# A change to a kernel

A Trainium2 kernel in raw Bass. Each change is traced through the code before it is run; then its result is given, and at the end why.

## The inputs

From the reference program:

~~~python
kernel_name = 'mk_xattn_seq_d4_seqx_r4_14c2b4'
~~~

The reference program's inputs, by name, type and shape:

~~~text
x: float32 [8, 256, 512]
ctx_2048: float32 [8, 256, 512]
mask_BxS2_ik0: int32 [8, 256]
L0_xattn_ln1_w: float32 [512]
L0_xattn_ln1_b: float32 [512]
L0_xattn_ln2_w: float32 [512]
L0_xattn_ln2_b: float32 [512]
L0_xattn_maa_x: float32 [512]
L0_xattn_maa_w1: float32 [512, 160]
L0_xattn_maa_w2: float32 [5, 32, 512]
L0_xattn_maa_stack: float32 [1, 5, 512]
L0_xattn_time_decay: float32 [512]
L0_xattn_td_w1: float32 [512, 64]
L0_xattn_td_w2: float32 [64, 512]
L0_xattn_u: float32 [32, 16, 1]
L0_xattn_Wr: float32 [512, 512]
L0_xattn_Wk: float32 [512, 512]
L0_xattn_Wv: float32 [512, 512]
L0_xattn_Wg: float32 [512, 512]
L0_xattn_Wo: float32 [512, 512]
L0_xattn_gn_w: float32 [512]
L0_xattn_gn_b: float32 [512]
L0_xattn_ffn_maa_k: float32 [512]
L0_xattn_ffn_maa_r: float32 [512]
L0_xattn_Wfk: float32 [512, 512]
L0_xattn_Wfr: float32 [512, 512]
L0_xattn_Wfv: float32 [512, 512]
L1_xattn_q_w: float32 [512, 512]
L1_xattn_q_b: float32 [512]
L1_xattn_kv_w: float32 [512, 1024]
L1_xattn_kv_b: float32 [1024]
L1_xattn_out_w: float32 [512, 512]
L1_xattn_out_b: float32 [512]
L1_xattn_postnorm_w: float32 [512]
L1_xattn_mlp_w1: float32 [512, 2048]
L1_xattn_mlp_b1: float32 [2048]
L1_xattn_mlp_w2: float32 [2048, 512]
L1_xattn_mlp_b2: float32 [512]
L2_xattn_ln1_w: float32 [512]
L2_xattn_ln1_b: float32 [512]
L2_xattn_ln2_w: float32 [512]
L2_xattn_ln2_b: float32 [512]
L2_xattn_maa_x: float32 [512]
L2_xattn_maa_w1: float32 [512, 160]
L2_xattn_maa_w2: float32 [5, 32, 512]
L2_xattn_maa_stack: float32 [5, 512]
L2_xattn_time_decay: float32 [512]
L2_xattn_decay_w1: float32 [512, 64]
L2_xattn_decay_w2: float32 [64, 512]
L2_xattn_faaaa: float32 [32, 16]
L2_xattn_Wr: float32 [512, 512]
L2_xattn_Wk: float32 [512, 512]
L2_xattn_Wv: float32 [512, 512]
L2_xattn_Wg: float32 [512, 512]
L2_xattn_Wo: float32 [512, 512]
L2_xattn_gn_w: float32 [512]
L2_xattn_gn_b: float32 [512]
L2_xattn_ffn_maa_k: float32 [512]
L2_xattn_ffn_maa_r: float32 [512]
L2_xattn_ffn_Wk: float32 [512, 512]
L2_xattn_ffn_Wr: float32 [512, 512]
L2_xattn_ffn_Wv: float32 [512, 512]
L3_xattn_w_q: float32 [512, 512]
L3_xattn_w_k: float32 [512, 512]
L3_xattn_w_v: float32 [512, 512]
L3_xattn_w_o: float32 [512, 512]
L3_xattn_alpha: float32 []
~~~

## The kernel

This version passes the check below. Parts that the changes do not touch are left out, as marked.

~~~python
import numpy as np
from contextlib import ExitStack
from dataclasses import dataclass
import concourse.bass as bass
from concourse import mybir
F32 = mybir.dt.float32
F32R = mybir.dt.float32r
I32 = mybir.dt.int32
ALU = mybir.AluOpType
ACT = mybir.ActivationFunctionType
AX = mybir.AxisListType.X
P = 128
E = 512
NC = E // P
B = 8
T = 256
TT = T // P
S = 16
HT = P // S
DM = 32
DD = 64
NG = 16
EPS = 1e-5
(LN1W, LN1B, MAAX, DECAY, BONUS, GNW, GNB, LN2W, LN2B, FMK, FMR) = range(11)
NPAR = 11
JOBS = (A_XK, G_PG, D_XT, A_PK, C_OT, D_FR, A_XV, D_FK, A_XW, A_PV, C_GNT, D_FV, A_XR, A_PD1, C_WO, A_PD2, A_PR,
        A_XG, F_XT, A_CF, F_W1) = range(21)
NJ = len(JOBS)
(E_XT, E_FR, E_FK, E_FV) = EARLY = tuple(range(21, 25))
KIND = {E_XT: D_XT, E_FR: D_FR, E_FK: D_FK, E_FV: D_FV}
LAST_JOBS = (G_PG, D_XT, C_OT, D_FR, C_GNT, C_WO, D_FK, D_FV, E_XT, E_FK, E_FR)
END_JOBS = (C_OT, D_FV, C_GNT, C_WO, E_XT, E_FK, E_FR, E_FV)
BUFFER = {A_XK: 0, G_PG: 1, D_XT: 0, A_PK: 1, C_OT: 0, D_FR: 1, A_XV: 0, D_FK: 1, A_XW: 0, A_PV: 1, C_GNT: 0, D_FV: 1,
          A_XR: 0, A_PD1: 1, C_WO: 0, A_PD2: 1, A_PR: 0, A_XG: 1, F_XT: 0, A_CF: 1, F_W1: 0}
LAST_BUFFER = {G_PG: 1, D_XT: 0, C_OT: 1, D_FR: 0, C_GNT: 1, C_WO: 1, D_FK: 0, D_FV: 1, E_XT: 0, E_FK: 1, E_FR: 0}
END_BUFFER = {D_FV: 1, C_OT: 0, C_GNT: 0, C_WO: 0, E_XT: 1, E_FK: 0, E_FR: 1, E_FV: 0}
BEHIND = {**{j: 2 for j in (D_XT, D_FR, D_FK, D_FV)}, **{j: 1 for j in (C_OT, C_GNT, C_WO)}, G_PG: 0,
          **{j: -1 for j in (A_XK, A_PK, A_XV, A_XW, A_PV, A_XR, A_PD1, A_PD2, A_PR, A_XG, A_CF)},
          **{j: -2 for j in (F_XT, F_W1)}, **{j: 1 for j in EARLY}}
EVACUATED = {A_XK: ("shift_mixed", 5, 1), G_PG: ("g", 1, 1), D_XT: ("mix2", 10, 10), A_PK: ("k", 1, 1),
             C_OT: ("gn_scaled", 1, 1), D_FR: ("gate2", 1, 1), A_XV: ("shift_mixed", 5, 2), D_FK: ("relu", 1, 1),
             A_XW: ("shift_mixed", 5, 3), A_PV: ("v", 1, 1), C_GNT: ("gated", 1, 1), D_FV: ("x_new", 1, 1),
             A_XR: ("shift_mixed", 5, 4), A_PD1: ("tanh_d", 4, 4), C_WO: ("x_mid", 1, 1), A_PD2: ("ew", 1, 1),
             A_PR: ("ruk", 1, 1), A_XG: ("shift_mixed", 5, 5), F_XT: ("mix0", 4, 4), A_CF: ("uv", 1, 1),
             F_W1: ("tanh1", 8, 8), E_XT: ("mix2", 10, 10), E_FR: ("gate2", 1, 1), E_FK: ("relu", 1, 1),
             E_FV: ("x_new", 1, 1)}
TURN = {A_XK: 0, A_XV: 1, A_XW: 2, A_XR: 3, A_XG: 4}
FIELD = {A_XK: 0, A_XV: 2, A_XW: 1, A_XR: 3, A_XG: 4}
FIELDS = (0, 2, 1, 3)
(V_LN2, V_NORM2, V_LN1, V_ROOT, V_SCALE, V_READ_O, GUEST) = range(100, 107)
PE_SLOTS = [[A_XK, G_PG], [D_XT, A_PK, C_OT], [], [D_FR], [A_XV], [D_FK], [A_XW], [A_PV, C_GNT], [],
            [D_FV, A_XR, A_PD1, C_WO], [], [A_PD2], [A_PR, A_XG], [F_XT, A_CF], [], [F_W1]]
ACT_SLOTS = [[], [G_PG, D_XT], [A_PK, C_OT], [D_FR], [], [D_FK], [], [A_PV, C_GNT], [], [], [A_PD1], [A_PD2],
             [A_PR, V_NORM2], [V_LN1], [F_XT], [F_W1]]
DVE_SLOTS = [[A_XK], [G_PG, D_XT], [], [V_ROOT, C_OT], [A_XV], [], [A_XW], [], [C_GNT], [D_FV, A_XR],
             [V_LN1, C_WO, V_LN2], [], [], [A_PR, A_XG], [F_XT], [A_CF]]
POOL_SLOTS = [[A_XK], [], [], [], [A_XV], [], [A_XW], [], [], [], [A_XR, V_LN2], [V_LN1], [], [A_XG], [], []]
PE_LAST = [[G_PG], [D_XT], [C_OT], [], [D_FR], [C_GNT], [C_WO, D_FK], [], [], [D_FV], [E_XT], [], [E_FK], [E_FR],
           [], []]
ACT_LAST = [[], [G_PG, D_XT], [C_OT], [], [D_FR], [C_GNT], [], [], [D_FK, V_NORM2], [], [], [E_XT], [], [E_FK],
            [E_FR], []]
DVE_LAST = [[], [G_PG], [D_XT], [V_ROOT, C_OT], [], [], [C_GNT], [], [C_WO], [V_LN2], [D_FV], [], [E_XT], [], [], []]
POOL_LAST = [[], [], [], [], [], [], [], [], [V_LN2], [], [], [], [], [], [], []]
PE_END = ([C_OT, D_FV, C_GNT, GUEST, C_WO, GUEST, GUEST, E_XT, GUEST, GUEST, E_FK, E_FR, E_FV, GUEST, GUEST, GUEST],
          [C_OT, D_FV, C_GNT, GUEST, C_WO, GUEST, E_XT, GUEST, GUEST, E_FK, E_FR, E_FV])
ACT_END = ([C_OT, C_GNT, GUEST, GUEST, V_NORM2, GUEST, E_XT, GUEST, GUEST, E_FK, E_FR, GUEST, GUEST, GUEST],
           [C_OT, C_GNT, GUEST, GUEST, V_NORM2, E_XT, GUEST, GUEST, E_FK, E_FR])
DVE_END = [V_ROOT, C_OT, D_FV, C_GNT, C_WO, V_LN2, E_XT, E_FV]
POOL_END = [V_LN2]
R_ON_POOL = (2, 4, 8, 9, 13, 14)
LAG = 2
# ... lines 72 to 84 stand in the diff
ROOT_STEPS = 2 + 3 * NEWTON
def up_to(n, per, k):
    return n * per + k
def wait(eng, sem, value):
    if not (isinstance(value, int) and value <= 0):
        eng.wait_ge(sem, value)
def wait_apart(eng, s, sem, value):
    if not (isinstance(value, int) and value <= 0):
        eng.wait_ge(sem, value)
        eng.nop().then_inc(s["parted"], 1)
def in_step(t, j):
    if j in EARLY:
        return t == B or t == B - 1 and j != E_FV
    if j in KIND.values() and j != D_FV:
        return 2 <= t < B
    return 0 <= t - BEHIND[j] < B and not (j == D_FV and t > B)
def order(t):
    return {B - 1: LAST_JOBS, B: END_JOBS}.get(t, JOBS)
def buffer(t, j):
    return {B - 1: LAST_BUFFER, B: END_BUFFER}.get(t, BUFFER).get(j)
def slots(st, g, table, last, end):
    if st.first_t == B:
        return end if g == LAG else []
    return (last if st.first_t == B - 1 else table)[g]
@dataclass
class Piece:
    t: int
    slot: int
    product: int
    made: int
    out: int = 0
    streamed: bool = False
    kind: int = 0
    batch: int = 0
    q: int = 0
    gw: int = 0
    home: str = ""
    load: int = 0
    weights: int = 0
    next_weights: tuple = ()
    next_batch: int = -1
def context_sem(home):
    return "guest_ctx" if home == "gc" else "guest_ctx" + home[-1]
def all_pieces():
    layers, made, out, gw, loads, weights = [], 0, 0, 0, dict(gc=0, e0=0, e1=0, xin0=0, xin1=0), 0
    for layer in range(2):
# ... lines 131 to 137 stand in the diff
                if product > 0:
                    listed.append(Piece(t, g, sum(p.product >= 0 for p in listed), made))
                else:
                    per = 4 if streamed else 2
                    u, batch = unit + i // per, (unit + i // per) // 2
                    home = CONTEXT_IN[layer].get(batch, "gc")
                    sem = context_sem(home)
# ... lines 145 to 155 stand in the diff
            here = [n for n in after if n.home == p.home]
            stream = [n for n in after if n.streamed]
            if here and here[0].batch != p.batch:
                p.next_batch = here[0].batch
            if p.streamed and stream:
                p.next_weights = (stream[0].kind, stream[0].q)
        layers.append(listed)
    return layers
PIECES = all_pieces()
class Step:
    def __init__(self, layer, t, u=None):
        self.first_t, self.layer = t, layer
        self.t = tt = t if u is None else u * 2 + t
        self.parity = t % 2
        self.u = 0 if u is None else u
        self.wkv = 0 <= t < B
        self.mid, self.end = 0 <= t - 1 < B, 0 <= t - 2 < B
        self.ahead, self.first = 0 <= t + 1 < B, 0 <= t + 2 < B
        made = sum(in_step(i, j) for i in range(-2, t) for j in (*JOBS, *EARLY)) + layer * B * NJ
        self.jobs = made if u is None else u * (2 * NJ) + made
    def n(self, behind):
        return self.t + (B * self.layer - behind)
    def pieces(self, slot=None):
        return [p for p in PIECES[self.layer] if p.t == self.first_t and slot in (None, p.slot)]
    def at(self, value, per):
        return value if isinstance(self.u, int) else self.u * per + value
    def job(self, j):
        jobs = order(self.first_t)
        return self.jobs + sum(in_step(self.first_t, i) for i in jobs[:jobs.index(j) + 1])
    def last_user(self, j):
        at = buffer(self.first_t, j)
        for back in range(3):
            jobs = order(self.first_t - back)
            for i in reversed(jobs[:jobs.index(j)] if back == 0 else jobs):
                if buffer(self.first_t - back, i) == at and in_step(self.first_t - back, i):
                    return i, back
        return None, 0
def pipeline(eng, layer, body):
    for t in (-2, -1, 0, 1):
        body(Step(layer, t))
    with eng.Fori(0, 2) as u:
        body(Step(layer, 2, u))
        body(Step(layer, 3, u))
    for t in (6, 7, 8):
        body(Step(layer, t))
def rwkv_layer(nc, layer, k, sems, w, x_src, x_dst, v_rows, guest=None, products=None):
    ident, stT, s0, red, centre, same = (k[n] for n in ("ident", "stT", "s0", "red", "centre", "same"))
    tag = f"r{layer}_"
    with ExitStack() as ctx:
        def sb(name, shape, dt=F32):
            return ctx.enter_context(nc.sbuf_tensor(tag + name, shape, dt))
        wr, wk, wv, wg, wo = (sb(n, [P, NC, E]) for n in ("wr", "wk", "wv", "wg", "wo"))
        wfk, wfr, wfv = (sb(n, [P, NC, E]) for n in ("wfk", "wfr", "wfv"))
        w1 = sb("w1", [P, NC, 5 * DM])
        td1 = sb("td1", [P, NC, DD])
        w2 = sb("w2", [P, 6, E // 2])
        par = sb("par", [P, NPAR, NC])
        derived = sb("derived", [P, 4, NC])
        corner = sb("corner", [P, 2, B, NC])
        decay = [sb(f"decay{i}", [P, NC, T + 1]) for i in range(2)]
        kT = [sb(f"kT{i}", [P, NC, T]) for i in range(2)]
        rT = [sb(f"rT{i}", [P, NC, T]) for i in range(2)]
        gT = [sb(f"gT{i}", [P, NC, T]) for i in range(2)]
        uv = [sb(f"uv{i}", [P, NC, T]) for i in range(2)]
        xr = [sb(f"xr{i}", [P, TT, E]) for i in range(2)]
        oP = sb("oP", [P, NC, T])
        ring = [sb(f"ring{i}", [P, 4, T]) for i in range(RING)]
        xin = [sb(f"xin{i}", [P, 1024]) for i in range(2)]
        sx, m0, m1, vb = (sb(n, [P, 1024]) for n in ("sx", "m0", "m1", "vb"))
        ext = sb("ext", [P, NC, T + 1])
        c0, c1, e0, e1 = (sb(n, [P, 1024]) for n in ("c0", "c1", "e0", "e1"))
        th = sb("th", [P, 6, T])
        sameu = sb("sameu", [P, NC, P])
        of_decay, of_gate = slice(0, DD), slice(DD, DD + DM)
        small = sb("small", [P, 336])
        gc, gw, gs = sb("gc", [P, NC, T]), sb("gw", [P, NC, P]), sb("gs", [P, T])
        norms = {w: (small[:, o:o + 12].rearrange("p (a b) -> p a b", a=2),
                     small[:, o + 16:o + 20].rearrange("p (a b) -> p a b", a=2),
                     small[:, o + 24:o + 26], small[:, o + 28:o + 30], small[:, o + 20:o + 22])
                 for w, o in (("1", 0), ("2", 32))}
        hvar = small[:, 64:128]
        hve = small[:, 128:192]
        hrs = small[:, 192:256]
        nhalf = k["nhalf"]
        def cm(x):
            return x[:, :].rearrange("p (c t) -> p c t", c=NC)
        def tm(x):
            return x[:, :].rearrange("p (s e) -> p s e", s=TT)
        D = k["D"]
        dcm = [d[:, :, :].rearrange("p b (c t) -> p (b c) t", t=T) for d in D]
        O, r_now = k["O"][0][:, 0:T], k["O"][1][:, 0:T]
        wrep, guest_bank = k["V"]
        pieces_here = PIECES[layer]
        if products:
            held = [(wo, wfr), (wfk, wfv)]
            product_out = [x[:, :].rearrange("p (o n) -> p o n", n=E) for x in (c0, c1, e0, e1)]
        context = dict(e0=cm(e0), e1=cm(e1), xin0=cm(xin[0]), xin1=cm(xin[1]), gc=gc[:, :, :])
        first_streamed = [p for p in pieces_here if p.streamed][0]
        def guest_weights(p):
            return ((wfk, wfv) if p.t < 2 else (wk, wv))[p.kind]
        def guest_stage(p):
            if p.streamed:
                return gs[:, :]
            return xr[1][:, p.out % 2, :] if p.t < 2 else m1[:, p.out % 2 * E:p.out % 2 * E + E]
        s = sems
        xs = x_src.rearrange("b (s p) e -> b p s e", p=P)
        xd = x_dst.rearrange("b (s p) e -> b p s e", p=P)
        def target(st, j):
            at = buffer(st.first_t, j)
            return D[at], dcm[at]
        def mixed_in(st, turn, behind=-1):
            return (m0, m1)[(turn + st.parity + behind + 1) % 2]
        with nc.Block() as block:
            @block.sync
            def _(sp):
                def load(sem, *pairs):
                    for dst, name in pairs:
                        sp.dma_start(dst[:, :, :], w[name].rearrange("(c p) n -> p c n", p=P)).then_inc(s[sem], 16)
                def load_x(st):
                    if st.wkv:
                        wait_apart(sp, s, s["tanh_d"], up_to(st.n(0), 4, 4))
                    wait_apart(sp, s, s["x_loaded"], up_to(st.n(-2), 16, 0))
                    sp.dma_start(tm(xin[st.parity]), xs[st.t + 2]).then_inc(s["x_loaded"], 16)
                def load_ahead():
                    sp.dma_start(w2[:, :, :], w["w2"]).then_inc(s["weights_a"], 16)
                    load("weights_a", (wk, "Wk"), (wv, "Wv"), (td1, "td1"), (wr, "Wr"), (wg, "Wg"))
                def load_wo_wfr():
                    load("weights_c", (wo, "Wo"), (wfr, "Wfr"))
                def load_wfk_wfv():
                    load("weights_d", (wfk, "Wfk"), (wfv, "Wfv"))
                def load_context(home, batch):
                    sp.dma_start(context[home], guest["ctxT"][batch]).then_inc(s[context_sem(home)], 16)
                def load_behind():
                    if products:
                        for pair, dsts in zip(products["weights"], held):
                            for dram, dst in zip(pair, dsts):
                                sp.dma_start(dst[:, :, :], dram.rearrange("(c p) n -> p c n", p=P)).then_inc(s["prod_w"], 16)
                    else:
                        load_wo_wfr()
                        load_guest_weights(wfk, wfv)
                    for home in ("e0", "e1", "gc"):
                        first = [p.batch for p in pieces_here if p.home == home]
                        if first:
                            load_context(home, first[0])
                    load_piece(first_streamed.kind, first_streamed.q)
                def load_guest_weights(*dsts):
                    for dst, name in zip(dsts, ("keys_w", "values_w")):
                        sp.dma_start(dst[:, :, :], guest[name]).then_inc(s["guest_w"], 16)
                def load_piece(kind, q):
                    sp.dma_start(gw[:, :, :], guest[("keys_w", "values_w")[kind]][:, :, q * P:(q + 1) * P])\
                        .then_inc(s["guest_gw"], 16)
                def store_product(p):
                    i = p.product
                    if i % 2 == 1:
                        wait_apart(sp, s, s["guest_read"], p.made + 1)
                        sp.dma_start(products["out"][i // 4][:, 2 * (i // 2 % 2):2 * (i // 2 % 2) + 2, :],
                                     product_out[i // 2]).then_inc(s["prod_stored"], 16)
# ... lines 313 to 319 stand in the diff
                    batch, q, sem = st.at(p.batch, 1), p.q, s[f"guest_out{p.out % 2}"]
                    wait_apart(sp, s, s["guest_made"], st.at(p.made + 1, 8))
                    if p.next_weights:
                        load_piece(*p.next_weights)
                    if p.next_batch >= 0:
                        load_context(p.home, st.at(p.next_batch, 1))
                    wait_apart(sp, s, s["guest_read"], st.at(p.made + 1, 8))
                    stage = guest_stage(p)
                    if not p.streamed and p.kind == 0:
                        sp.dma_start(guest["keys"][batch][:, 2 * q:2 * q + 2, :], stage.rearrange("p (o t) -> p o t", t=T))\
                            .then_inc(sem, 16)
                    elif not p.streamed:
                        sp.dma_start(guest["values"][batch][:, q, :], stage).then_inc(sem, 16)
                    elif p.kind == 0:
                        sp.dma_start(guest["keys"][batch][:, q, :], stage).then_inc(sem, 16)
# ... lines 335 to 341 stand in the diff
                    wait_apart(sp, s, s["v"], up_to(st.n(-1), 1, 1))
                    for c in range(NC):
                        for q in range(4):
                            rows = v_rows[1 - st.parity][c * P + q:c * P + q + 1, :]
                            to = bass.AP(rows.tensor, rows.offset + 1, [[4 * T, 4], [S * T, HT], [1, T - 1]])
                            sp.dma_start(to, cm(vb)[32 * q:32 * q + 32, c, 0:T - 1]).then_inc(s["v_stored"], 16)
                    wait_apart(sp, s, s["v_stored"], up_to(st.n(-1), 16 * 16, 16 * 16))
                def load_v(parity, g):
                    c, jg = g // 4, g % 4
                    rows = v_rows[parity][c * P + 4 * jg:c * P + 4 * jg + 1, :]
                    spread = bass.AP(rows.tensor, rows.offset, [[S * T, HT], [0, S], [1, 4 * T]])
                    sp.dma_start(ring[g % RING][:, :, :].rearrange("p j t -> p (j t)"), spread)\
                        .then_inc(s[f"v_ring{g % RING}"], 16)
                def body(st):
                    if st.first_t == -2:
                        sp.dma_start(par[:, :, :], w["par"]).then_inc(s["weights"], 16)
                        load("weights", (w1, "w1"))
                    if st.first:
                        load_x(st)
                    if st.first_t == -2:
# ... lines 362 to 370 stand in the diff
                        wait_apart(sp, s, s["k"], up_to(n, 1, 1))
                        wait_apart(sp, s, s["v"], up_to(n, 1, 1))
                        wait_apart(sp, s, s["tanh_d"], up_to(n, 4, 4))
                        load_guest_weights(wk, wv)
                        for home in ("xin0", "xin1"):
                            load_context(home, [p.batch for p in pieces_here if p.home == home][0])
                    if st.first_t == 0:
                        for p in pieces_here:
                            if p.t < 0:
                                store_piece(st, p)
                    if st.mid:
                        wait_apart(sp, s, s["x_stored"], up_to(st.n(1), 16, -16))
                        sp.dma_start(tm_(xr[1 - st.parity]), xs[st.t - 1]).then_inc(s["x_residual"], 16)
                    for g in range(NG):
                        if g == NG - RING and st.ahead:
                            store_v(st)
                        if st.wkv:
                            wait_apart(sp, s, s["reduced"], up_to(st.n(0), NG, g + 1))
                        if st.wkv and g + RING < NG:
                            load_v(st.parity, g + RING)
                        if st.ahead and g + RING >= NG:
                            load_v(1 - st.parity, g + RING - NG)
                        if st.end and g == STORE_AT:
                            wait_apart(sp, s, s["x_new"], up_to(st.n(2), 1, 1))
                            sp.dma_start(xd[st.t - 2], tm_(xr[st.parity])).then_inc(s["x_stored"], 16)
                        if st.wkv:
                            for p in st.pieces(g + 1):
                                store_piece(st, p)
                    late = PE_END[layer][PE_END[layer].index(E_FV):].count(GUEST)
                    if st.first_t == B:
                        for p in st.pieces()[:len(st.pieces()) - late]:
                            store_piece(st, p)
                    if st.first_t == B:
                        wait_apart(sp, s, s["x_new"], up_to(st.n(1), 1, 1))
                        sp.dma_start(xd[st.t - 1], tm_(xr[1 - st.parity])).then_inc(s["x_stored"], 16)
                        for p in st.pieces()[len(st.pieces()) - late:]:
                            store_piece(st, p)
                def tm_(x):
                    return x[:, :, :]
                pipeline(sp, layer, body)
                sp.wait_ge(s["x_stored"], up_to(layer, 16 * B, 16 * B))
                for i in range(2):
                    sp.wait_ge(s[f"guest_out{i}"], 16 * (pieces_here[-1].out + 1) // 2)
                if products:
                    sp.wait_ge(s["prod_stored"], 16 * 4)
            @block.tensor
            def _(pe):
                pe.wait_ge(s["zeros"], up_to(layer, 5, 5))
                def free(st, j):
                    i, back = st.last_user(j)
                    if i is not None:
                        sem, per, k_ = EVACUATED[i]
                        pe.wait_ge(s[sem], up_to(st.n(BEHIND[i] + back), per, k_))
                    return target(st, j)
                def transposes_cm(dst, src):
                    for c in range(NC):
                        for tt in range(TT):
                            m = pe.transpose(dst[:, c, tt * P:(tt + 1) * P], src[:, tt, c * P:(c + 1) * P], ident[:, :])
                    return m
                def product_cm(dst, wt, x):
                    for o in range(NC):
                        for c in range(NC):
                            m = pe.matmul(dst[:, o, :], wt[:, c, o * P:(o + 1) * P], x[:, c, :],
                                          start=(c == 0), stop=(c == NC - 1))
                    return m
                def product_tm(dst, wt, x):
                    for tt in range(TT):
                        for c in range(NC):
                            m = pe.matmul(dst[:, tt, :], x[:, c, tt * P:(tt + 1) * P], wt[:, c, :],
                                          start=(c == 0), stop=(c == NC - 1))
                    return m
                def from_both_halves(dst, f):
                    for i in range(2):
                        for half in range(2):
                            rows = slice(DD * half, DD * half + DD)
                            m = pe.matmul(dst[:, 2 * half + i, :], w2[rows, f, i * P:(i + 1) * P], th[rows, f, :],
                                          start=True, stop=True)
                    return m
                def dense(st, j):
                    dt_, dc = free(st, j)
# ... lines 451 to 455 left out
                    elif j == D_FR:
                        pe.wait_ge(s["mix2"], up_to(n, 10, 10 if early else 5))
                        m = product_tm(dt_, wfr, cm(e0))
                    elif j == D_FK:
                        if st.first_t == 2:
                            pe.wait_ge(s["weights_d"], up_to(layer, 16 * 2, 16 * 2))
                        pe.wait_ge(s["mix2"], up_to(n, 10, 5 if early else 10))
                        m = product_cm(dc, wfk, cm(e1))
                    elif j == D_FV:
                        pe.wait_ge(s["kk"], up_to(n, 1, 1))
                        m = product_tm(dt_, wfv, cm(e1))
# ... lines 467 to 475 left out
                    elif j == C_WO:
                        if st.first_t == 1:
# ... lines 478 to 517 left out
                def product(p):
                    i = p.product
# ... lines 520 to 528 left out
                def guest_piece(st, p):
                    if p.product >= 0:
                        return product(p)
                    q, x = p.q, context[p.home]
                    wait(pe, s["guest_read"], st.at(p.made, 8))
                    if p.streamed:
                        pe.wait_ge(s["guest_gw"], st.at(16 * (p.gw + 1), 16 * 8))
                    elif q == 0:
                        pe.wait_ge(s["guest_w"], 16 * 2 * p.weights)
                    if q == 0:
                        pe.wait_ge(s[context_sem(p.home)], st.at(16 * p.load, 16))
                    if not p.streamed and p.kind == 0:
                        for o in range(2):
                            m = keys_tile(guest_bank[:, o * T:(o + 1) * T], guest_weights(p), x, 2 * q + o)
                    elif not p.streamed:
                        for c in range(NC):
                            m = pe.matmul(guest_bank[:, :], x[:, c, q * P:(q + 1) * P], guest_weights(p)[:, c, :],
                                          start=(c == 0), stop=(c == NC - 1))
                    elif p.kind == 0:
                        m = keys_tile(guest_bank[:, 0:T], gw, x, 0)
                    else:
                        for tt in range(TT):
                            at = slice(tt * P, (tt + 1) * P)
                            for c in range(NC):
                                m = pe.matmul(guest_bank[:, at], x[:, c, at], gw[:, c, :],
                                              start=(c == 0), stop=(c == NC - 1))
                    m.then_inc(s["guest_made"], 1)
                def reduce_heads(st, g, behind):
                    c, jg = g // 4, g % 4
                    n = st.n(behind)
                    if jg == 0:
                        wait(pe, s["o_read"], up_to(n, NC, c))
                    on_pool = sum(i <= g for i in R_ON_POOL)
                    if g in R_ON_POOL:
                        pe.wait_ge(s["rs_pool"], up_to(n, len(R_ON_POOL), on_pool))
                    else:
                        pe.wait_ge(s["rs"], up_to(n, NG - len(R_ON_POOL), g + 1 - on_pool))
                    for q in range(4):
                        m = pe.matmul(O[32 * q:32 * q + 32, :], red[:, jg, :], ring[g % RING][:, q, :],
                                      start=(jg == 0), stop=(jg == 3))
                    m.then_inc(s["reduced"], 1)
                def body(st):
                    if st.first_t == -2:
                        pe.wait_ge(s["weights"], up_to(layer, 16 * 2, 16 * 2))
                        pe.wait_ge(s["ready"], up_to(layer, 14, 14))
                    if st.first_t == -1:
                        pe.wait_ge(s["weights_a"], up_to(layer, 16 * 6, 16 * 6))
                    ended = iter(st.pieces())
                    for g in range(NG):
                        if g >= LAG and st.wkv:
                            reduce_heads(st, g - LAG, 0)
                        if g < LAG and st.mid:
                            reduce_heads(st, g - LAG + NG, 1)
                        for j in slots(st, g, PE_SLOTS, PE_LAST, PE_END[layer]):
                            if j == GUEST:
                                guest_piece(st, next(ended))
                            elif in_step(st.first_t, j):
                                dense(st, j)
                        if st.first_t < B:
                            for p in st.pieces(g):
                                guest_piece(st, p)
                pipeline(pe, layer, body)
            @block.scalar
            def _(act):
                act.wait_ge(s["weights"], up_to(layer, 16 * 2, 16 * 2))
                act.wait_ge(s["zeros"], up_to(layer, 5, 5))
                act.wait_ge(s["ready"], up_to(layer, 14, 14))
                def normalise(st, n, which, x, out):
                    _, _, _, rstd, shift = norms[which]
                    act.wait_ge(s["rstd" + which], up_to(n, 4, 4))
                    for tt in range(TT):
                        act.activation(out[:, tt, :], x[:, tt, :], ACT.Identity, bias=shift[:, tt:tt + 1],
                                       scale=rstd[:, tt:tt + 1]).then_inc(s["normed" + which], 1)
                def dense(st, j):
                    if j in (V_LN1, V_NORM2):
                        if j == V_LN1 and st.first:
                            normalise(st, st.n(-2), "1", tm(xin[st.parity]), tm(xin[st.parity]))
                        if j == V_NORM2 and st.mid:
                            normalise(st, st.n(1), "2", xr[1 - st.parity], tm(c1))
                        return
                    if not in_step(st.first_t, j):
                        return
                    dt_, dc = target(st, j)
                    q, n = st.parity, st.n(BEHIND[j])
                    act.wait_ge(s["dense"], st.job(j))
                    early, j = j in EARLY, KIND.get(j, j)
                    if j == D_XT:
                        wait(act, s["x_new"], up_to(n, 1, 0))
                        if products and st.first_t == 2:
                            act.wait_ge(s["prod_stored"], 16 * 4)
                        for i, e in ((1, e1), (0, e0)) if early else ((0, e0), (1, e1)):
                            for c in range(NC):
                                m = act.activation(cm(e)[:, c, :], dc[:, c, :], ACT.Identity,
                                                   bias=par[:, LN2B, c:c + 1], scale=derived[:, 2 * i, c:c + 1])
                            m.then_inc(s["tmp2"], 1)
                    elif j == D_FR:
                        act.activation(tm(e0), dt_[:, :, :], ACT.Tanh, scale=0.5).then_inc(s["gate2"], 1)
                    elif j == D_FK:
                        act.activation(cm(e1), dc, ACT.Relu).then_inc(s["relu"], 1)
                        act.wait_ge(s["relu"], up_to(n, 1, 1))
                        act.activation(e1[:, :], e1[:, :], ACT.Square).then_inc(s["kk"], 1)
                    elif j == C_OT:
                        wait(act, s["x_mid"], up_to(n, 1, 0))
                        if products and st.first_t == 1:
                            act.wait_ge(s["prod_stored"], 16 * 2)
                        act.activation(tm(c0), dt_[:, :, :], ACT.Square).then_inc(s["squared"], 1)
                    elif j == C_GNT:
                        for c in range(NC):
                            m = act.activation(dc[:, c, :], dc[:, c, :], ACT.Identity,
                                               bias=par[:, GNB, c:c + 1], scale=par[:, GNW, c:c + 1])
                        m.then_inc(s["gn_affine"], 1)
                    elif j == F_XT:
                        for c in range(NC):
                            m = act.activation(dc[:, c, :], dc[:, c, :], ACT.Identity,
                                               bias=par[:, LN1B, c:c + 1], scale=par[:, LN1W, c:c + 1])
                        m.then_inc(s["affine1"], 1)
                        wait(act, s["mixed"], up_to(st.n(-1), 5, 5) if st.ahead else 0)
                        act.activation(ext[:, :, 0:1], stT[:, bass.ds(st.t + 2, 1), 1, :].rearrange("p a c -> p c a"),
                                       ACT.Copy).then_inc(s["ext"], 1)
                        act.wait_ge(s["affine1"], up_to(n, 1, 1))
                        act.activation(ext[:, :, 1:T + 1], dc, ACT.Copy).then_inc(s["ext"], 1)
                    elif j == F_W1:
                        for f in FIELDS:
                            for half in range(2):
                                act.activation(th[DD * half:DD * half + DM, f, :], dt_[f * DM:(f + 1) * DM, 0, 0:T],
                                               ACT.Tanh).then_inc(s["tanh1"], 1)
                    elif j == A_PK:
                        wait(act, s["kv"], up_to(n, NG, -NG))
                        act.activation(kT[1 - q][:, :, :], dc, ACT.Copy).then_inc(s["k"], 1)
                    elif j == A_PR:
                        wait(act, s["rs_pool"], up_to(n, len(R_ON_POOL), -len(R_ON_POOL)))
                        act.activation(rT[1 - q][:, :, :], dc, ACT.Copy).then_inc(s["r"], 1)
                    elif j == A_PD1:
                        for half in range(2):
                            act.activation(th[DD * half:DD * half + DD, 5, :], dt_[of_decay, 0, 0:T],
                                           ACT.Tanh).then_inc(s["tanh_d"], 1)
                        for half in range(2):
                            act.activation(th[DD * half:DD * half + DM, 4, :], dt_[of_gate, 0, 0:T],
                                           ACT.Tanh).then_inc(s["tanh_d"], 1)
                    elif j == A_PD2:
                        new = decay[1 - q][:, :, 1:T + 1]
                        for c in range(NC):
                            m = act.activation(new[:, c, :], dc[:, c, :], ACT.Exp, bias=par[:, DECAY, c:c + 1])
                        m.then_inc(s["ew"], 1)
                        act.wait_ge(s["ew"], up_to(n, 1, 1))
                        act.activation(new, new, ACT.Exp, scale=-1.0).then_inc(s["decay"], 1)
                    elif j == A_PV:
                        wait(act, s["uv"], up_to(n, 1, 0))
                        wait(act, s["v_stored"], up_to(n, 16 * 16, 0))
                        act.activation(cm(vb), dc, ACT.Copy).then_inc(s["v"], 1)
                    elif j == G_PG:
                        wait(act, s["gated"], up_to(n, 1, -1))
                        act.activation(gT[q][:, :, :], dc, ACT.Tanh, scale=0.5).then_inc(s["g_tanh"], 1)
                def read_piece(st, p):
                    act.wait_ge(s["guest_made"], st.at(p.made + 1, 8))
                    if p.product >= 0:
                        act.activation(product_out[p.product // 2][:, p.product % 2, :], guest_bank[:, :], ACT.Copy)\
                           .then_inc(s["guest_read"], 1)
                        return
                    stage = guest_stage(p)
                    if p.streamed:
                        wait(act, s[f"guest_out{(p.out + 1) % 2}"], st.at(16 * ((p.out + 1) // 2), 16 * 4))
                    else:
                        wait(act, s[f"guest_out{p.out % 2}"], 16 * (p.out // 2))
                    if p.kind == 0 and guest["bias"]:
                        tiles = 1 if p.streamed else 2
                        for o in range(tiles):
                            at, col = slice(o * T, o * T + T), tiles * p.q + o
                            m = act.activation(stage[:, at], guest_bank[:, at], ACT.Identity,
                                               bias=k["keys_bias"][:, col:col + 1])
                        m.then_inc(s["guest_read"], 1)
                    else:
                        m = act.activation(stage, guest_bank[:, 0:T] if p.streamed else guest_bank[:, :], ACT.Copy)
                        m.then_inc(s["guest_read"], 1)
                def next_decay(batch_parity, n, c):
                    if c == 0:
                        act.wait_ge(s["decay"], up_to(n, 1, 1))
                    wait(act, s["scanned"], up_to(n, 2 * NG, 8 * c))
                    act.activation(wrep[:, :].rearrange("p (j t) -> p j t", t=T),
                                   decay[batch_parity][:, c:c + 1, 0:T].broadcast_to([P, 2, T]),
                                   ACT.Copy).then_inc(s["wrep"], 1)
                def next_r(st, c):
                    n = st.n(0)
                    if c == 0:
                        act.wait_ge(s["r"], up_to(n, 1, 1))
                    wait(act, s["rs"], up_to(n, NG - len(R_ON_POOL), sum(i < 4 * c and i not in R_ON_POOL for i in range(NG))))
                    act.activation(r_now, rT[st.parity][:, c, :], ACT.Copy).then_inc(s["r_now"], 1)
                def body(st):
                    ended = iter(st.pieces())
                    for g in range(NG):
                        if st.first_t == -1 and g == FIRST_DECAY_AT:
                            next_decay(1 - st.parity, st.n(-1), 0)
                        if st.wkv and g % 4 == 0:
                            if g > 0 or st.first_t > 0:
                                next_decay(st.parity, st.n(0), g // 4)
                            next_r(st, g // 4)
                        if st.first_t < B:
                            for p in st.pieces(g - 1):
# ... lines 727 to 793 left out
            def _(dve):
                dve.wait_ge(s["weights"], up_to(layer, 16 * 2, 16 * 2))
# ... lines 796 to 829 left out
                def dense(st, j):
# ... lines 831 to 852 left out
                    if not in_step(st.first_t, j):
# ... lines 854 to 856 left out
                    if j in (D_XT, E_XT):
                        for i, e in ((1, e1), (0, e0)) if j == E_XT else ((0, e0), (1, e1)):
# ... lines 859 to 866 left out
                    elif j in (D_FV, E_FV):
# ... lines 868 to 870 left out
                        dve.scalar_tensor_tensor(out=dt_[:, :, :], in0=tm(e0), scalar=1.0, in1=dt_[:, :, :],
# ... lines 872 to 875 left out
                    elif j == C_OT:
                        dve.wait_ge(s["hrs"], up_to(n, ROOT_STEPS, ROOT_STEPS))
                        if in_step(st.first_t, D_XT):
# ... lines 879 to 968 left out
class LatentStep:
    def __init__(self, n, u=None):
# ... lines 971 to 973 left out
        self.first, self.last = n == 0, n == B
# ... lines 975 to 1589 left out
RWKV_SEMS = """weights weights_a weights_c weights_d zeros ready dense k r v uv ruk decay ew tanh_d tanh1 shift_mixed mixed g g_tanh
# ... lines 1591 to 1600 left out
prod_w prod_stored""".split()
def four_layers(nc, t, out):
    scratch = [nc.dram_tensor(f"x_after_{i}", [B, T, E], F32, kind="Internal").ap() for i in range(3)]
    with ExitStack() as ctx:
# ... lines 1605 to 1618 left out
        keys_w, values_w = (nc.dram_tensor(n, [P, NC, E], F32, kind="Internal").ap() for n in ("keys_w", "values_w"))
# ... lines 1620 to 1642 left out
        rwkv_layer(nc, 0, k, s, rw(0), t["x"], scratch[0], v_rows,
# ... lines 1644 to 1646 left out
                   products=dict(weights=((t["x_wk"], t["x_wq"]), (t["x_wv"], t["x_wo"])), out=(keys_w, values_w)))
# ... lines 1648 to 1707 left out
~~~

## The check

Each version is built for the chip and then run in the instruction-level simulator with its race detector on. The run must end, and the outputs must be finite and agree with the reference within bounds. A version can fail by a data race, a semaphore race, a deadlock, NaN or inf, wrong values, a read of memory that it has not written, or a refusal by the build. The simulator fills memory that was never written with NaN and refuses most reads of bytes that still belong to an earlier tile.

## Change 1, to the kernel above

~~~diff
--- before.py
+++ after.py
@@ -72,13 +72,12 @@
 READ_AFTER = 2
 STORE_AT = 12
 FIRST_DECAY_AT = 13
-GUEST_SLOTS = ({0: (3, 6, 10, 14), 1: (1, 3, 6, 8, 10, 11, 13, 14), 2: (2, 8, 10, 14), 6: (1, 2, 4, 6, 8, 10, 13, 14),
-                7: (1, 3, 5, 8, 11, 14), B: range(8)},
+GUEST_SLOTS = ({1: (2, 4, 6, 8, 12, 14), 2: (2, 8, 10, 14), 6: (2, 8, 10, 14), 7: (1, 3, 5, 7, 9, 11, 13, 14), B: range(8)},
                {0: (2, 4, 6, 8, 10, 14), 1: (2, 4, 6, 8, 10, 14), 2: (2, 8, 10, 14), 6: (2, 8, 10, 14),
                 7: (1, 3, 5, 8, 11, 14), B: range(4)})
-PRODUCT_SLOTS = ({-1: (13, 14), 0: (2, 5, 8, 11), 1: (2, 5)}, {})
-STREAMED = (range(0, 7), range(2, 7))
-CONTEXT_IN = ({5: "xin1", 6: "xin0"}, {0: "e0", 1: "e1", 2: "e0", 6: "xin0", 7: "xin1"})
+PRODUCT_SLOTS = ({-1: (13, 14), 0: (2, 3, 5, 8, 10, 11)}, {})
+STREAMED = range(2, 7)
+CONTEXT_IN = ({4: "xin0", 5: "xin1", 7: "xin0"}, {0: "e0", 1: "e1", 2: "e0", 6: "xin0", 7: "xin1"})
 RING = 8
 LEAD = 3
 NEWTON = 3
@@ -131,7 +130,7 @@
         listed, unit, held = [], 0, {}
         for t in range(-1, B + 1):
             like = 2 if 2 <= t < 6 else t
-            streamed = t in STREAMED[layer]
+            streamed = t in STREAMED
             slots_ = sorted([(g, i, -1) for i, g in enumerate(GUEST_SLOTS[layer].get(like, ()))] +
                             [(g, i, 1) for i, g in enumerate(PRODUCT_SLOTS[layer].get(t, ()))])
             for g, i, product in slots_:
@@ -145,11 +144,11 @@
                     if held.get(home) != batch:
                         held[home], loads[sem] = batch, loads.get(sem, 0) + 1
                     listed.append(Piece(t, g, -1, made, out, streamed, u % 2, batch, i % per, gw, home, loads[sem],
-                                        0 if streamed else weights + (1 if layer == 0 or t < 2 else 2)))
+                                        0 if streamed else weights + (1 if t < 2 else 2)))
                     out, gw = out + 1, gw + streamed
                 made += 1
             unit += len(GUEST_SLOTS[layer].get(like, ())) // (4 if streamed else 2)
-        weights += 1 + layer
+        weights += 2
         guests = [p for p in listed if p.product < 0]
         for p in guests:
             after = [n for n in guests if n.out > p.out]
@@ -313,7 +312,7 @@
                     if i == 3:
                         load_wo_wfr()
                     if i == 7:
-                        load_wfk_wfv()
+                        load_guest_weights(wfk, wfv)
                 def store_piece(st, p):
                     if p.product >= 0:
                         return store_product(p)
@@ -335,7 +334,7 @@
                     else:
                         sp.dma_start(guest["values"][batch][:, :, q * P:(q + 1) * P],
                                      stage.rearrange("p (s n) -> p s n", n=P)).then_inc(sem, 16)
-                    if not products and (p.t, p) == (1, st.pieces()[-1]):
+                    if (p.t, p) == (1, st.pieces()[-1]):
                         load_wfk_wfv()
                 def store_v(st):
                     sp.wait_ge(s["v_edge"], 16)
@@ -362,9 +361,9 @@
                         load_ahead()
                     if st.first_t == -1:
                         load_behind()
-                    if not products and st.first_t == 2:
+                    if st.first_t == 2:
                         for i in range(2):
-                            last = max(p.out for p in pieces_here if p.t < 2 and p.out % 2 == i)
+                            last = max(p.out for p in pieces_here if p.t < 2 and p.product < 0 and p.out % 2 == i)
                             wait_apart(sp, s, s[f"guest_out{i}"], 16 * (last // 2 + 1))
                     if st.first_t == B - 1:
                         n = st.n(0)
~~~

### Trace

1. The hunks in order.
- `GUEST_SLOTS`, `PRODUCT_SLOTS`: layer 0 has guests in steps 1, 2–5, 6, 7, 8, and all eight products in steps -1 and 0. PE, ACT and SP are touched, with `guest_bank` and the guest counters.
- `STREAMED = range(2, 7)` for both layers: layer 0 step 1 now uses whole weights and two stages.
- `CONTEXT_IN[0]`: batches 4 and 7 in `xin0`, 5 in `xin1`, the rest in `gc`.
- `streamed = t in STREAMED`: follows the constant.
- Weights numbering: 1 before step 2 and 2 after it; `weights += 2` per layer (`guest_w`).
- `store_product`, i == 7: loads guest weights into `wfk`, `wfv`.
- `store_piece`: `load_wfk_wfv()` after step 1's last piece in both layers (`weights_d`).
- Step 2: the wait on `guest_out0/1` before `xr[1]` is reloaded now covers layer 0.

2. Unit coverage. Step 1: 6 slots / 2 = units 0–2. Steps 2–6: 4 slots / 4 = one unit each, units 3–7. Step 7: 8 / 2 = units 8–11. Step 8: 8 / 2 = units 12–15. That is 16 units, eight batches of keys and values. Inside `Fori`, step 2 is unit 3 (batch 1, values) and step 4 is unit 5 (batch 2, values). Step 3 is unit 4 (batch 2, keys) and step 5 is unit 6 (batch 3, keys). `st.at(p.batch, 1)` gives these. All outputs are covered.

3. Counters. Products have `made` 0–7. Guests start at 8: step 1 is 8–13, step 2 is 14–17, step 3 is 18–21, and u adds 8, as `st.at(p.made + 1, 8)` does. `out`: step 1 is 0–5, steps 2–5 are 6–21, step 6 is 22–25, step 7 is 26–33, step 8 is 34–41. The end wait is `16 * (41 + 1) // 2` = 336 = 21 stores per parity, which matches. Layer 1 starts at the even number 42, so its parities hold. `gw` in layer 0 runs 0–19; `load_behind` loads the first streamed weights, now kind 1, q 0, and each later one follows through `next_weights`. Step 3's last piece asks for (1, 0), right for step 4 and, at u = 1, for step 6.

4. `guest_w`. Layer 0 loads two tensors at product 7 (32) and two at step 7 (64). PE waits `16 * 2 * p.weights` = 32, then 64. Layer 1 gets 3 and 4 against 96 from `load_behind` and 128 from its step 7. No load is issued while the earlier pair is unwaited, because the SP has passed a `guest_made` that follows the PE's wait.

5. Does loading `guest["keys_w"]` right after product 7's store read DRAM that the store is still writing? The Trainium skill says in DMA: Bandwidth & Descriptors that two DMAs are not ordered even on one queue, so an aliased tensor would race. The layer 0 `guest` dictionary is in left-out lines. The printed lines still bear on it: before the change `load_behind` at step -1 called `load_piece(first_streamed.kind, first_streamed.q)`, with a streamed piece at step 0 slot 3, and this read `guest["keys_w"]` before any product was stored. Had that been the product output, the passing version would have read unwritten DRAM. So layer 0's guest weights are another tensor, and the suspicion closes.

6. `wfk`, `wfv` lifetime. Products 4–7 read them by `held`; the SP waits `guest_read >= p.made + 1` = 8 before the overwrite. Step 1 reads them through `guest_weights(p)` for `p.t < 2`. After out 5 the SP waits `guest_made >= 14` and `guest_read >= 14`, then issues `load_wfk_wfv()`. PE had waited for both guest tensors (32) before those matmuls, so the overwrite follows the earlier load. The model's first reader is D_FK at step 2, after `weights_d >= 32`. `wo`, `wfr` reload after product 3 at step 0, still before C_WO at step 1.

7. Product outputs. Products 4, 5 write `e0` and 6, 7 write `e1`, all in step 0. ACT's D_XT in step 2 waits `prod_stored >= 64`; C_OT in step 1 waits 32 before writing `c0`. Can later stores fill that 32? Stores 1, 3, 5 and 7 may now all be in flight. Before the change store 5 (step 0, slot 11) could also be pending beside that wait, so the kind of overlap is not new, but the skill's warning about one semaphore with two DMAs in flight applies. Store 7 is issued later than 1 and 3, by several slots of PE and ACT work. This stays a residual risk; no printed line orders the completion of stores 1 and 3 before store 7's issue.

8. The two stages. Step 1 uses `xr[1][:, out % 2, :]`. The residual load in step 1 goes to `xr[0]` and in step 2 to `xr[1]`. The new wait takes last outs 4 and 5, hence 48 on each semaphore: three stores each, all of step 1. ACT waits `16 * (out // 2)` before reuse, so each parity has one store in flight. Out 6 moves to `gs` and waits `guest_out1 >= 48`; out 7 waits `guest_out0 >= 64`, which is out 6's own store. Closed.

9. Contexts. `gc` holds batches 0, 1, 2, 3, 6 with loads 1–5. The load of 1 follows batch 0's last piece, 2 and 3 come in `Fori` from step 2's last piece, and 6 follows step 6's last piece. PE's step 2 wait is 32, u = 1 gives 48, equal to batch 2's load 3. `xin0` gets batch 4 at step 7's start and batch 7 after piece 3 of step 7 (slot 7), when `guest_made` shows its readers done. `guest_ctx0` counts 1, 2; PE waited for 1 before 2 is issued. Layer 1's numbering continues from these. Both `xin` buffers were already filled at this same place, behind the `k`, `v`, `tanh_d` waits.

10. Step 7's stage `m1`. A_PR of step 6 uses turn 3: `(3 + 0 - 1 + 1) % 2` = 1, so `m1`. G_PG of step 7 needs turn 4's buffer, `m0`. ACT writes `m1` only after `guest_made` from a PE piece that follows A_PR; MATMULs complete in program order (TensorE: Matmul & The Clock Gate). Closed.

11. Could adjacent slots deadlock? Products at slots 2, 3: PE's slot 3 waits for ACT's read at g = 3, which needs only the product of slot 2. Slots 10, 11: ACT reads product 6 at g = 11 before turning to A_PD2. Slots 13, 14 in step 7: ACT at g = 14 reads out 32 after out 30's store, which the SP issues at g = 8 after PE's slot 10. Out 33 needs out 31, stored at SP g = 10 after PE's slot 12. In steps 0 to 7 no slot is 0 or 15, so the SP (`g + 1`) and ACT (`g - 1`) meet every piece. Step 8 still has eight pieces against eight `GUEST` entries in both `PE_END[0]` and `ACT_END[0]`. No cycle appears.

12. Weighing. No certain fault was found; totals, weights and contexts agree. The riskiest new access is the overwrite of `wfk`, `wfv` by guest weights and then by the model's weights, closed by `wait_apart(sp, s, s["guest_read"], ...)` in `store_product` and `store_piece`. What remains is the shared `prod_stored` wait of 32 and the unseen guest dictionary. The forecast is a pass.

Verdict before the run: it passes the check (chance of passing: 80 in 100).

### Result

The version failed with a semaphore race.

~~~text
SemaphoreRace: Activation (I-3514) waits for semaphore $249 s_prod_stored >= 32, which can be met by SP (I-137) (incremented it to 16), SP (I-149) (incremented it to 32) and also by SP (I-169) (incremented it to 48), SP (I-202) (incremented it to 64): on hardware the wait may pass after either.
~~~

## Trying a fix

Step 7 left this open. I-169 (48) and I-202 (64) are ordered after neither C_OT's wait for 32 nor stores I-137 and I-149. Making SP wait for 32 before product 5's store orders both after the counted pair, for every waiter on 32.

~~~diff
--- before.py
+++ after.py
@@ -307,4 +307,6 @@
                     i = p.product
                     if i % 2 == 1:
+                        if i == 5:
+                            wait_apart(sp, s, s["prod_stored"], 16 * 2)
                         wait_apart(sp, s, s["guest_read"], p.made + 1)
                         sp.dma_start(products["out"][i // 4][:, 2 * (i // 2 % 2):2 * (i // 2 % 2) + 2, :],
~~~

When SP passes the new wait, only the stores after products 1 and 3 have been issued, so 32 means both landed; the stores after 5 and 7 follow in SP's program order. Both counted stores stand earlier on SP, so no cycle forms, and the totals stay at 64. D_XT and the end wait count all four. The remaining risk is a fault hidden behind this message, in the guest weights or the left-out lines; a pass is likelier. Chance of passing: 80 in 100.

The patched version passed the check.

The run confirms that SP's wait for 32 before product 5's store closes the race; the patched version was not run on a chip. It is a cure: stores 5 and 7 can no longer fill the count C_OT takes. It gives up their overlap with stores 1 and 3, and SP's later work waits too. C_OT's own `16 * 2` is another place to mend, as `16 * 4`.

## Why change 1 failed

An increment that a wait does not count is safe when it is ordered after the wait or after the increments that the wait counted; this is the race detector's rule for a wait for at least a count. The Trainium skill's page on DMA: Bandwidth & Descriptors gives the ground: engine completions of a later DMA can fill the count of an earlier one.

Before the change, product 7 sat in slot 5 of step 1. ACT read it at g = 6, after C_OT at g = 2, and its store waited for that `guest_read`. The message names product 5's store too (I-169). That store was issued in step 0 before the change as well. On a chip ACT could overwrite `c0` while its store still reads it (not run).

The trace in hindsight. Step 7 went wrong in its weighing. It reached the exact place and wrote that "no printed line orders the completion of stores 1 and 3 before store 7's issue". It then let the finding go as "a residual risk", because store 5 could overlap the wait before the change and store 7 comes "several slots" later. Elapsed slots order nothing. That the kind of overlap was not new was not shown either: the kernel before the change passed the same detector, which names store 5 only after it.

One comparison that was missing is for store 7 itself. Old slot 5 of step 1 placed ACT's read behind C_OT; new slot 11 of step 0 places it ahead, so the order through `wait_apart(sp, s, s["guest_read"], p.made + 1)` was lost. Step 12 should have ranked this first. The overwrite of `wfk` and `wfv`, which it named as riskiest, drew no fault in the patched version's run.

To carry over. When a change moves DMAs that share a semaphore ahead of a wait below their final total, check for each later DMA whether its issue still depends on that wait, or on the completion of the DMAs that it counts; if on neither, the count no longer tells which DMA has landed.
